# A change to a kernel

A Trainium2 kernel in Tile. Each change is traced through the code before it is run; then its result is given, and at the end why.

## The inputs

The reference program's inputs, by name, type and shape:

~~~text
L0_attn_x: float32 [1, 4096, 256]
L0_attn_Wq: float32 [256, 256]
L0_attn_bq: float32 [256]
L0_attn_Wk: float32 [256, 256]
L0_attn_bk: float32 [256]
L0_attn_Wv: float32 [256, 256]
L0_attn_bv: float32 [256]
L0_attn_Wo: float32 [256, 256]
L0_attn_bo: float32 [256]
L0_attn_dp_w1: float32 [256, 128]
L0_attn_dp_b1: float32 [128]
L0_attn_ln_g: float32 [128]
L0_attn_ln_b: float32 [128]
L0_attn_dp_w2: float32 [128, 1]
L0_attn_dp_b2: float32 [1]
L0_attn_g_w1: float32 [1, 16]
L0_attn_g_b1: float32 [16]
L0_attn_g_w2: float32 [16, 1]
L0_attn_g_b2: float32 [1]
L0_ffn_w_shared_in: float32 [256, 512]
L0_ffn_w_shared_out: float32 [256, 256]
L0_ffn_w1_shared: float32 [256, 512]
L0_ffn_w2: float32 [8, 256, 256]
L0_ffn_w_gate: float32 [256, 8]
L0_ffn_gate_bias: float32 [8]
L0_c: float32 [1, 256]
L0_wmod: float32 [256, 1536]
L1_attn_Wq: float32 [256, 256]
L1_attn_Wk: float32 [256, 256]
L1_attn_Wv: float32 [256, 256]
L1_attn_Wb: float32 [256, 4]
L1_attn_Wgamma: float32 [256, 4]
L1_attn_rot_logit: float32 [4]
L1_attn_conv_q: float32 [256, 4]
L1_attn_conv_k: float32 [256, 4]
L1_attn_conv_v: float32 [256, 4]
L1_attn_o_norm_w: float32 [64]
L1_attn_Wo: float32 [256, 256]
L1_attn_frac_conv_w: float32 [4, 256, 2]
L1_attn_frac_gate_w: float32 [256, 1]
L1_attn_frac_gate_b: float32 [1]
L1_attn_mixer_norm_w: float32 [256]
L1_ffn_weight_q: int8 [256, 256]
L1_ffn_weight_scale: float32 [256]
L1_ffn_bias: float32 [256]
L1_c: float32 [1, 256]
L1_wmod: float32 [256, 1536]
~~~

## The kernel

This version passes the check below. Parts that the changes do not touch are left out, as marked.

~~~python
from contextlib import ExitStack
import concourse.bass as bass
import concourse.tile as tile
from concourse import mybir
from concourse._compat import with_exitstack
F32 = mybir.dt.float32
F32R = mybir.dt.float32r
BF16 = mybir.dt.bfloat16
I8 = mybir.dt.int8
I32 = mybir.dt.int32
AF = mybir.ActivationFunctionType
ALU = mybir.AluOpType
AX = mybir.AxisListType
PSUM = bass.MemoryType.PSUM
P = 128
S = 4096
C = 256
NT = S // P
NB = S // 512
MASKED = -1e30
LN_EPS = 1e-5
V_N = 16 * 17 + 15
AHEAD = 4
HIGH = -4096
ROUND = 12582912.0
K_ID = 0
K_ONE = K_ID + P
K_RANK = K_ONE + 1
K_N = K_RANK + 8
C_QK = 0
C_KQ = C_QK + P
C_N = C_KQ + P
D_INC = 0
D_CH = D_INC + P
D_EYE = D_CH + 4
D_N = D_EYE + 16 * 32
LEAD = 26
RATE = 14 / 15
KEPT = 9
def _constants():
# ... lines 41 to 60 left out
    trig = np.concatenate([np.cos(ang), np.sin(ang)], axis=1).astype(f)
    return {"const_k": k, "const_causal": causal, "const_delta": delta, "const_trig": trig}
def _straightest(low, high):
    path, n = [float(low[0])], len(low) - 1
    while len(path) <= n:
        x, y = len(path) - 1, path[-1]
        least, most, at_least, at_most = -1e9, 1e9, n, n
        for z in range(x + 1, n + 1):
            a, b = (low[z] - y) / (z - x), (high[z] - y) / (z - x)
            if a > most:
                at, slope = at_most, most
                break
            if b < least:
                at, slope = at_least, least
                break
            if a >= least:
                least, at_least = a, z
            if b <= most:
                most, at_most = b, z
        else:
            at, slope = at_least, max(least, 0.0)
        path += [y + slope * (w - x) for w in range(x + 1, at + 1)]
    return path
class _Net:
    def __init__(self, ctx, tc, a, out):
        self.ctx, self.tc, self.nc, self.a, self.out = ctx, tc, tc.nc, a, out
        self.n = 0
    def t(self, pool, shape, tag, dt=F32, bufs=None):
        self.n += 1
        more = {} if bufs is None else {"bufs": bufs}
        return pool.tile(shape, dt, tag=tag, name=f"{tag}_{self.n}", **more)
    def rows(self, pool, vec, n, tag):
        t = self.t(pool, [P, n], tag)
        self.nc.sync.dma_start(out=t, in_=vec.partition_broadcast(P))
        return t
    def cols(self, pool, vec, n, tag):
        t = self.t(pool, [P, n], tag)
        self.nc.sync.dma_start(out=t, in_=vec.rearrange("(k p) -> p k", p=P))
        return t
    def weight(self, pool, w, n, tag):
        t = self.t(pool, [P, 2, n], tag)
        self.nc.sync.dma_start(out=t, in_=w.rearrange("(k p) n -> p k n", p=P))
        return t
    def power(self, pool, src, n, tag):
        r = self.t(pool, [P, n], tag)
        self.nc.gpsimd.tensor_tensor(r, src, self.mhalf[:, 0:n], ALU.pow)
        return r
    def normed(self, pool, x, tag):
        nc = self.nc
# ... lines 110 to 121 left out
    def transposed(self, psum, tag, src, outs, scale, bias):
        nc = self.nc
        for k in range(2):
            ps = self.t(psum, [P, 512], tag)
            for s in range(4):
                nc.tensor.transpose(
                    ps[:, s * P : (s + 1) * P], src[:, s, k * P : (k + 1) * P], self.ident
                )
            nc.scalar.activation(
                outs[k], ps, AF.Identity, bias=bias[:, k : k + 1], scale=scale[:, k : k + 1]
            )
    def mm(self, out, lhsT, rhs, start=True, skip=False):
        self.tc.keep_in_program_order(
            self.nc.tensor.matmul(out, lhsT, rhs, start=start, stop=True, skip_group_check=skip)
        )
    def setup(self):
        nc, a = self.nc, self.a
        self.const = cp = self.ctx.enter_context(self.tc.tile_pool(name="const", bufs=1))
        self.k = self.t(cp, [P, K_N], "k")
        nc.sync.dma_start(out=self.k, in_=a["const_k"])
        self.ident = self.k[:, K_ID : K_ID + P]
        self.identb = self.t(cp, [P, P], "identb", BF16)
        nc.vector.tensor_copy(self.identb, self.ident)
        self.mhalf = self.t(cp, [P, 8], "mhalf")
        nc.vector.memset(self.mhalf, -0.5)
        with self.tc.tile_pool(name="modw", bufs=2) as wp, self.tc.tile_pool(
# ... lines 148 to 150 left out
    def modulation(self, layer, wp, pp):
# ... lines 152 to 161 left out
        ps = self.t(pp, [P, 8], "pc")
        for n, part in enumerate((0, 1, 3, 4)):
            for ch in range(2):
                for k in range(2):
# ... lines 166 to 177 left out
        for part, name in ((2, "ga"), (5, "gb"), (3, "sbr"), (4, "cbr")):
            if layer == 0 and part in (3, 4):
                continue
            pr = self.t(pp, [P, C], "pr")
# ... lines 182 to 188 left out
            elif name == "cbr":
                nc.vector.tensor_scalar(row, pr, 1.0, None, ALU.add)
            else:
                g = self.t(wp, [P, C], "g")
                nc.vector.tensor_copy(g, pr)
# ... lines 194 to 200 left out
            m[name] = row
        return m
    def attention(self):
        nc, tc, a = self.nc, self.tc, self.a
        ap_ = self.ctx_attn
        self.vall = self.t(ap_, [P, NT, V_N], "vall")
        self.kts = [[self.t(ap_, [P, S], f"kt{i}{p}", F32R) for p in range(2)] for i in range(2)]
        for pair in self.kts:
            for kt in pair:
                nc.gpsimd.memset(kt.bitcast(F32), 1.0)
        nc.gpsimd.memset(self.vall, 1.0)
        dp = self.ctx.enter_context(tc.tile_pool(name="halves", bufs=1, space=bass.MemoryType.DRAM))
        self.kd = self.t(dp, [3 * C, S], "kd")
        self.qd = self.t(dp, [3 * C, S], "qd")
        causal = self.t(ap_, [P, C_N], "causal", BF16)
        nc.gpsimd.dma_start(out=causal, in_=a["const_causal"])
        self.masks = []
        for at in (C_QK, C_KQ):
            four = self.t(ap_, [P, 4, P], f"mask{at}", BF16)
            nc.vector.tensor_copy(four, causal[:, at : at + P].unsqueeze(1).to_broadcast([P, 4, P]))
            self.masks.append(four)
        self.mxs = [self.t(ap_, [P, 4, 4, 2 + NB], f"mx{i}") for i in range(2)]
        for m in self.mxs:
            nc.gpsimd.memset(m, MASKED)
        steps = [(0, T) for T in range(4)]
        for g in range(3):
            steps += [(g, 7), (g + 1, 0), (g, 6), (g + 1, 1), (g, 5), (g, 4), (g + 1, 2), (g + 1, 3)]
        self.steps = steps + [(3, T) for T in (7, 6, 5, 4)]
        with ExitStack() as c:
            e = c.enter_context
            self.qp = e(tc.tile_pool(name="q", bufs=AHEAD))
            self.rowp = e(tc.tile_pool(name="rowp", bufs=2))
            self.ps_m = e(tc.tile_pool(name="ps_m", bufs=2, space=PSUM))
            self.order_maxima()
            self.attn_inputs()
            self.pexp = e(tc.tile_pool(name="pexp", bufs=10))
            self.small = e(tc.tile_pool(name="asmall", bufs=2))
            self.ps_e = e(tc.tile_pool(name="ps_e", bufs=3, space=PSUM))
            self.ps_o = e(tc.tile_pool(name="ps_o", bufs=1, space=PSUM))
            self.interleave()
    def order_maxima(self):
        steps = self.steps
        self.halves_of = [2 * (4 * T + 3) for _, T in steps]
        order = []
        for k, n in enumerate(self.halves_of):
            order += [(k, False)] * 3 + ([(k - 1, True)] if k else []) + [(k, False)] * (n - 3)
        order.append((len(steps) - 1, True))
        self.order = order
        self.need = [order.index((k, True)) + 1 for k in range(len(steps))]
        self.first = [order.index((k, False)) for k in range(len(steps))] + [len(order)]
        self.streams, self.q, self.done = {}, {}, 0
    def ahead(self, upto):
        while self.done < upto:
            k, _ = self.order[self.done]
            if k not in self.streams:
                self.streams[k] = iter(self.maxima(*self.steps[k], k))
            next(self.streams[k])()
            self.done += 1
    def interleave(self):
        steps, need, first, order, ahead = self.steps, self.need, self.first, self.order, self.ahead
        start = [sum(self.halves_of[:k]) for k in range(len(steps) + 1)]
        last = {g: max(i for i, step in enumerate(steps) if step[0] == g) for g, _ in steps}
        low, high = [self.done] * (start[-1] + 1), [len(order)] * (start[-1] + 1)
        for k in range(len(steps)):
            for at in range(max(start[k] - 4, 0), len(low)):
                low[at] = max(low[at], need[k])
            for at in range(start[k], start[k + 1] + 1):
                loaded = k + AHEAD - (k > 0 and at < start[k] + 4)
                high[at] = min(high[at], first[min(loaded, len(steps))])
        pace = _straightest(low, [max(h, l) for h, l in zip(high, low)])
        self.load_keys(1)
        values, tail = None, None
        for i, (g, T) in enumerate(steps):
            if i and i + AHEAD - 1 < len(steps):
                self.load_queries(*steps[i + AHEAD - 1])
            for of, at in last.items():
                if at == i - 1 and of + 2 < 4:
                    self.load_keys(of + 2)
            ahead(need[i])
            for n, (logits, made) in enumerate(self.weighted(g, T)):
                for half in range(2):
                    logits[half]()
                    ahead(round(pace[start[i] + 2 * n + half + 1]))
                    if half and tail is not None:
                        tail()
                        tail = None
                    if values is not None:
                        tail = values(half) or tail
                values = made
        values(0)
        values(1)()
    def load_keys(self, g, b=None):
        cols = slice(0, S) if b is None else slice(512 * b, 512 * (b + 1))
        for h in range(4):
            pair, par = divmod(h, 2)
            r = 48 * (4 * g + h)
            self.nc.sync.dma_start(
                out=self.kts[g % 2][pair][64 * par : 64 * par + 48, cols].bitcast(F32),
                in_=self.kd[r : r + 48, cols],
            )
    def load_queries(self, g, T):
        cols = slice(512 * T, 512 * (T + 1))
        qs = [self.t(self.qp, [P, 512], f"q{pair}", F32R) for pair in range(2)]
        for h in range(4):
            pair, par = divmod(h, 2)
            r = 48 * (4 * g + h)
            self.nc.sync.dma_start(
                out=qs[pair][64 * par : 64 * par + 48, :].bitcast(F32), in_=self.qd[r : r + 48, cols]
            )
        self.q[g, T] = qs
    def attn_inputs(self):
        nc, tc, a = self.nc, self.tc, self.a
        m = self.mods[0]
        gate = self.t(self.ctx_attn, [P, NT], "gate")
        with tc.tile_pool(name="aw", bufs=1) as wp, tc.tile_pool(name="ain", bufs=2) as ip, tc.tile_pool(
            name="aps", bufs=4, space=PSUM
        ) as pp:
# ... lines 318 to 343 left out
            for b in range(NB):
                x4 = self.t(ip, [P, 4, C], "x4")
                nc.sync.dma_start(out=x4, in_=xs[:, 4 * b : 4 * b + 4, :])
                self.normed(ip, x4, "a")
                cols = slice(512 * b, 512 * (b + 1))
                hT = self.t(ip, [P, 2, 512], "hT")
                self.transposed(pp, "ps", x4, [hT[:, k, :] for k in range(2)], m["ca"], m["sa"])
# ... lines 351 to 369 left out
                for s2 in range(2):
# ... lines 371 to 377 left out
                    for s in range(2):
                        nc.vector.tensor_tensor(
                            self.values(4 * b + 2 * s2 + s),
                            ps[:, s, :].rearrange("p (h d) -> p h d", d=16),
                            bv.rearrange("p (h d) -> p h d", d=16),
# ... lines 383 to 398 left out
                pd = self.t(pp, [16, 512], "ps")
                nc.tensor.matmul(pd, w2b, gel, start=True, stop=True)
                g16 = self.t(ip, [16, 512], "g16", bufs=1)
                nc.scalar.activation(g16, pd, AF.Gelu, bias=gbias, scale=gw1)
                pg = self.t(pp, [P, 4], "ps")
                for s in range(4):
                    nc.tensor.matmul(
                        pg[:, s : s + 1], g16[:, s * P : (s + 1) * P], gw2, start=True, stop=True
                    )
                nc.vector.tensor_copy(glog[:, 4 * b : 4 * b + 4], pg)
                if 1 <= b <= AHEAD:
                    self.load_queries(*self.steps[b - 1])
                self.ahead(min(self.first[min(b, AHEAD)], self.first[AHEAD] * b // (NB - 1)))
            nc.scalar.activation(gate, glog, AF.Tanh, bias=gb2)
            for n in range(NT):
                v = self.values(n)
                nc.gpsimd.tensor_scalar(v, v, gate[:, n : n + 1], 1.0, ALU.mult, ALU.mult)
    def values(self, n):
        return self.vall[:, n, 0 : 16 * 17].rearrange("p (h d) -> p h d", d=17)[:, :, 0:16]
    def maxima(self, g, T, k):
        nc = self.nc
        kts, qs = self.kts[g % 2], self.q[g, T]
        mx = self.mxs[k % 2]
        pieces = []
        def add(pair, tiles, reduced, masked=False):
            ps = []
            def piece():
                ps.append(self.t(self.ps_m, [P, 2, 512], "m"))
                if masked:
                    for par in range(2):
                        self.mm(
                            ps[0][:, par, :], self.identb, self.masks[0].rearrange("p s k -> p (s k)"), skip=True
                        )
                for s, at, lo, w in tiles:
                    for par in range(2):
                        rows = slice(64 * par, 64 * par + 48)
                        self.mm(
                            ps[0][:, par, at : at + w],
                            qs[pair][rows, s * P : (s + 1) * P],
                            kts[pair][rows, lo : lo + w],
                            start=not masked,
                            skip=masked,
                        )
                reduced(ps[0])
            pieces.append(piece)
        def largest(pair, s, at, w, col):
            def reduced(ps):
                nc.vector.tensor_reduce(
                    mx[:, 2 * pair : 2 * pair + 2, s, col], ps[:, :, at : at + w], AX.X, ALU.max
                )
            return reduced
        def diagonal(pair):
            def reduced(ps):
                nc.vector.tensor_reduce(
                    mx[:, 2 * pair : 2 * pair + 2, :, 0],
                    ps.rearrange("p h (s k) -> p h s k", k=P),
                    AX.X,
                    ALU.max,
                )
            return reduced
        for pair in range(2):
            add(pair, [(s, P * s, 512 * T + P * s, P) for s in range(4)], diagonal(pair), masked=True)
            def both(ps, pair=pair):
                largest(pair, 1, 0, P, 1)(ps)
                largest(pair, 3, P, 3 * P, 1)(ps)
# ... lines 464 to 469 left out
        def halves():
            nm = self.t(self.rowp, [P, 4, 4], "nm")
            nc.vector.tensor_reduce(nm, mx[:, :, :, 0 : 2 + T], AX.X, ALU.max, negate=True)
            hi = pad[:, :, :, 0].rearrange("p s h -> p h s")
            nc.vector.tensor_scalar(hi.bitcast(I32), nm.bitcast(I32), HIGH, None, ALU.bitwise_and)
            nc.vector.tensor_tensor(pad[:, :, :, 1].rearrange("p s h -> p h s"), nm, hi, ALU.subtract)
        last = pieces[-1]
        pieces[-1] = lambda: (last(), halves())
        def queries():
            ps = self.t(self.ps_m, [P, 2, 512], "m")
            for s in range(4):
                self.mm(ps[0:8, 0, s * P : (s + 1) * P], pad[:, s].rearrange("p h z -> p (h z)"), self.ident)
            rows = self.t(self.rowp, [8, 512], "mrow")
            nc.scalar.copy(rows, ps[0:8, 0, :])
            for h in range(4):
                pair, par = divmod(h, 2)
                nc.sync.dma_start(
                    out=qs[pair][64 * par + 48 : 64 * par + 50, :].bitcast(F32), in_=rows[2 * h : 2 * h + 2, :]
                )
        pieces.append(queries)
        return pieces
    def weighted(self, g, T):
        nc = self.nc
        kts, qs = self.kts[g % 2], self.q.pop((g, T))
        po = self.t(self.ps_o, [P, 512], "o")
        units = [((j, 0, 512),) for j in range(4 * T)]
        units.append(tuple((4 * T + r, P * r, P) for r in range(4)))
        units.append(((4 * T, P, 384), (4 * T + 2, 384, P)))
        units.append(((4 * T + 1, 256, 256),))
        def times_values(n, es, half):
            parts, at = [], 0
            for j, lo, w in units[n]:
                parts.append((j, lo, w, at))
                at += w
            if len(parts) == 1:
                j, lo, w, at = parts[0]
                parts = [(j, lo, w // 2, at), (j, lo + w // 2, w // 2, at + w // 2)]
            some = parts[: len(parts) // 2] if half == 0 else parts[len(parts) // 2 :]
            for i, (j, lo, w, at) in enumerate(some):
                for h in range(4):
                    head = 17 * (4 * g + h)
                    self.mm(
                        po[32 * h : 32 * h + 32, lo : lo + w],
                        self.vall[:, j, head : head + 32],
                        es[h][:, at : at + w],
                        start=(n == 0 and i == 0 and half == 0),
                        skip=True,
                    )
            if half == 0 or n + 1 < len(units):
                return None
            ot = self.t(self.small, [P, 512], "ot")
            nc.scalar.copy(ot, po)
            return lambda: self.divided(g, T, ot)
        def logits(n, es, pair):
            masked = n == 4 * T
            pss = [self.t(self.ps_e, [P, 512], "e") for _ in range(2)]
            if masked:
                for ps in pss:
                    self.mm(ps, self.identb, self.masks[1].rearrange("p s k -> p (s k)"), skip=True)
            at = 0
            for j, lo, w in units[n]:
                for par, ps in enumerate(pss):
                    rows = slice(64 * par, 64 * par + 50)
                    self.mm(
                        ps[:, at : at + w],
                        kts[pair][rows, j * P : (j + 1) * P],
                        qs[pair][rows, lo : lo + w],
                        start=not masked,
                        skip=masked,
                    )
                at += w
            for ps in pss:
                e = self.t(self.pexp, [P, 512], "e")
                nc.scalar.activation(e[:, 0:at], ps[:, 0:at], AF.Exp)
                es.append(e)
        for n in range(len(units)):
            es = []
            yield (
                [lambda n=n, es=es, pair=pair: logits(n, es, pair) for pair in range(2)],
                lambda half, n=n, es=es: times_values(n, es, half),
            )
    def divided(self, g, T, ot):
        nc = self.nc
        ps = self.t(self.ps_m, [P, 2, 512], "m")
        pt = ps[:, 0, :].rearrange("p (s h d) -> p s h d", h=4, d=32)
        for s in range(4):
            self.tc.keep_in_program_order(
                nc.tensor.transpose(pt[:, s].rearrange("p h d -> p (h d)"), ot[:, s * P : (s + 1) * P], self.ident)
            )
        rec = self.t(self.small, [P, 4, 4], "rec")
        nc.vector.reciprocal(rec, pt[:, :, :, 16])
        nc.vector.tensor_tensor(
            self.o[:, 4 * T : 4 * T + 4, 64 * g : 64 * (g + 1)].rearrange("p s (h d) -> p s h d", d=16),
            pt[:, :, :, 0:16],
            rec.unsqueeze(3).to_broadcast([P, 4, 4, 16]),
            ALU.mult,
        )
    def mixture(self):
        nc, tc = self.nc, self.tc
        with ExitStack() as c:
            e = c.enter_context
            self.mw = e(tc.tile_pool(name="mw", bufs=1))
            self.ms = e(tc.tile_pool(name="ms", bufs=2))
            self.pa = e(tc.tile_pool(name="mpa", bufs=4, space=PSUM))
            self.pb = e(tc.tile_pool(name="mpb", bufs=4, space=PSUM))
# ... lines 575 to 577 left out
            for b in range(NB):
                ahead = self.before_experts(b + 1) if b + 1 < NB else []
                slots = [0, 0, 1, 2, 3, 5, 7, 7, 9, 10, 10, 11, 12, 13, 14, 15, 16, 17]
                for n, f in enumerate(self.experts(b)):
                    f()
                    while ahead and slots[-len(ahead)] <= n:
                        ahead.pop(0)()
    def halves(self, full, high, low, ordered=True):
        nc = self.nc
        cut = self.t(self.ms, [P, 512], "cut")
        ins = nc.vector.tensor_scalar(cut.bitcast(I32), full.bitcast(I32), HIGH, None, ALU.bitwise_and)
        if ordered:
            self.dv(ins)
        nc.scalar.copy(high, cut)
        nc.gpsimd.tensor_tensor(low, full, cut, ALU.subtract)
    def mixture_weights(self):
# ... lines 594 to 597 left out
        def load(b):
            nc.sync.dma_start(out=self.x[:, 4 * b : 4 * b + 4, :], in_=xs[:, 4 * b : 4 * b + 4, :])
# ... lines 600 to 610 left out
        for name, tag in (("L0_ffn_w_shared_in", "wsi"), ("L0_ffn_w1_shared", "w1s")):
# ... lines 612 to 614 left out
            for k in range(2):
                self.halves(full[:, k], t[:, 0, k], t[:, 1, k], ordered=False)
            w["in"].append(t)
        w["so"] = self.weight(wp, a["L0_ffn_w_shared_out"], C, "wso")
        nc.gpsimd.tensor_tensor(
# ... lines 620 to 623 left out
        for k in range(2):
            for e in range(0, 8, 2):
                es = slice(e, e + 2)
                full = self.t(self.ms, [P, 2, C], "w2f")
                nc.sync.dma_start(
                    out=full,
                    in_=a["L0_ffn_w2"][es, k * P : (k + 1) * P, :].rearrange("e p c -> p e c"),
                )
                nc.vector.tensor_tensor(full, full, gb2, ALU.mult)
                parts = (full, w["2"][:, 0, k, es], w["2"][:, 1, k, es])
                self.halves(*(t.rearrange("p e c -> p (e c)") for t in parts), ordered=False)
        for b in range(1, NB):
            load(b)
    def before_experts(self, b):
# ... lines 638 to 644 left out
        wd = self.t(sp, [P, 4, 8], "wd")
        self.hidden = (hid0, hid1, wd) if b == 0 else self.hidden
        self.following = (hid0, hid1, wd)
        st = self.t(sp, [P, 4, 6], "st")
# ... lines 649 to 652 left out
        def biased(b):
            if b < NB:
                x4 = self.x[:, 4 * b : 4 * b + 4, :]
                nc.gpsimd.tensor_tensor(x4, x4, w["bo"].unsqueeze(1).to_broadcast([P, 4, C]), ALU.add)
        def attended(k):
            ps = self.t(self.pa, [P, 512], "a")
            for s in range(4):
                self.tp(ps[:, s * P : (s + 1) * P], self.o[:, 4 * b + s, k * P : (k + 1) * P], self.ident)
            nc.scalar.copy(oT[:, k, :], ps)
            if k == 0 and b == 0:
                biased(0)
        def projected(half):
            ps = self.t(self.pa, [P, 2, C], "a")
            for s2 in range(2):
                s = 2 * half + s2
                for k in range(2):
                    self.mma(ps[:, s2, :], oT[:, k, s * P : (s + 1) * P], w["o"][:, k, :], k, 2)
            xh = x4[:, 2 * half : 2 * half + 2, :]
            self.dv(nc.vector.tensor_tensor(xh, ps, xh, ALU.add))
            for s in (2 * half, 2 * half + 1):
                self.dv(nc.vector.bn_stats(st[:, s, :], x4[:, s, :]))
        def statistics():
            for s in range(4):
                self.dv(nc.vector.bn_aggr(mv[:, s, :], st[:, s, :]))
            ve = self.t(sp, [P, 4], "ve")
            self.dv(nc.vector.tensor_scalar(ve, mv[:, :, 1], LN_EPS, None, ALU.add))
            nc.gpsimd.tensor_tensor(rs, ve, self.mhalf[:, 0:4], ALU.pow)
            biased(b + 1)
        def applied():
            self.dv(nc.vector.scalar_tensor_tensor(nm, mv[:, :, 0], -1.0, rs, ALU.mult, ALU.mult))
            for s in range(4):
                nc.scalar.activation(
                    xn[:, s, :], x4[:, s, :], AF.Identity, bias=nm[:, s : s + 1], scale=rs[:, s : s + 1]
                )
        def by_channel(k):
            ps = self.t(self.pa, [P, 512], "a")
            for s in range(4):
                self.tp(ps[:, s * P : (s + 1) * P], xn[:, s, k * P : (k + 1) * P], self.ident)
            nc.scalar.activation(
                hT[:, k, :], ps, AF.Identity, bias=m["sb"][:, k : k + 1], scale=m["cb"][:, k : k + 1]
            )
            self.halves(hT[:, k], hs[:, 0, k], hs[:, 1, k])
        def wide(t):
            return t.unsqueeze(2).to_broadcast([P, 4, 8])
        def gate():
            pg = self.t(self.pa, [P, 4, 8], "a")
# ... lines 699 to 708 left out
            ex = self.t(sp, [P, 4, 8], "ex")
            nc.scalar.activation(ex, lg, AF.Exp)
            self.ex = ex
        def chosen():
# ... lines 713 to 720 left out
            for n in range(2):
# ... lines 722 to 725 left out
                self.dv(nc.vector.tensor_tensor(one, one, rank, ALU.mult))
                first = self.t(sp, [P, 4], f"first{n}")
                self.dv(nc.vector.tensor_reduce(first, one, AX.X, ALU.max))
                self.dv(nc.vector.tensor_tensor(one, one, wide(first), ALU.is_equal))
                if n == 0:
                    left = self.t(sp, [P, 4, 8], "left")
                    self.dv(nc.vector.scalar_tensor_tensor(left, one, -2.0, pr, ALU.mult, ALU.add))
                    picked = one
                else:
                    self.dv(nc.vector.tensor_tensor(picked, picked, one, ALU.add))
            self.dv(nc.vector.tensor_tensor(wd, pr, picked, ALU.mult))
        sums = {}
        def hidden(i, hc, second):
            sums[second] = ps = self.t(self.pa, [P, 512], "a")
            cols = slice(second * C + hc * P, second * C + (hc + 1) * P)
            products = [(k, wi, hi) for k in range(2) for wi, hi in ((0, 0), (0, 1), (1, 0))]
            for n, (k, wi, hi) in enumerate(products):
                self.mma(ps, w["in"][i][:, wi, k, cols], hs[:, hi, k, :], n, len(products))
            if not second:
                return
            sl = self.t(sp, [P, 512], "sl")
            nc.scalar.activation(sl, sums[0], AF.Silu)
            if i == 0:
                self.dv(nc.vector.tensor_tensor(hid0[:, hc, :], ps, sl, ALU.mult))
                return
            self.dv(nc.vector.tensor_tensor(sl, ps, sl, ALU.mult))
            self.halves(sl, hid1[:, 0, hc], hid1[:, 1, hc])
# ... lines 753 to 774 left out
        def shared(x, rows):
            ps = self.t(self.pb, [P, C], "b")
            for k in range(2):
                self.mma(ps, hid0[:, k, rows], w["so"][:, k, :], k, 2)
            self.dv(nc.vector.tensor_tensor(x, ps, x, ALU.add))
# ... lines 780 to 801 left out
    def layer1(self):
        nc, tc, a = self.nc, self.tc, self.a
        with ExitStack() as c:
            e = c.enter_context
            self.wp = wp = e(tc.tile_pool(name="lw", bufs=1))
            self.sp = e(tc.tile_pool(name="ls", bufs=2))
            self.kept = e(tc.tile_pool(name="lk", bufs=KEPT))
            self.dp = e(tc.tile_pool(name="ld", bufs=2, space=bass.MemoryType.DRAM))
            self.pf = e(tc.tile_pool(name="lf", bufs=4, space=PSUM))
            self.pw = e(tc.tile_pool(name="lpw", bufs=1, space=PSUM))
# ... lines 812 to 823 left out
            def alone(b):
                while self.solved < b + 1:
                    next(front, None)
                    self.solving()
# ... lines 828 to 831 left out
            for at in back:
# ... lines 833 to 835 left out
                while ahead >= 1.0:
                    next(front, None)
                    ahead -= 1.0
    def stream(self, parts):
        waiting = []
        def later(n, f, quiet=False):
            waiting.append([n, f, quiet])
        def due(step):
            for w in waiting:
                w[0] -= step
            while any(w[0] <= 0 for w in waiting):
                w = next(w for w in waiting if w[0] <= 0)
                waiting.remove(w)
                w[1]()
                if not w[2]:
                    yield None
        for at in parts(later):
            yield at
            yield from due(1)
        while waiting:
            yield from due(1)
    def layer1_weights(self):
# ... lines 858 to 865 left out
        for src, lo, hi in (("Wb", 0, 4), ("Wgamma", 4, 8), ("frac_gate_w", 8, 9)):
# ... lines 867 to 907 left out
        for half in range(2):
# ... lines 909 to 956 left out
        def statistics(ss):
            for s in ss:
                self.dv(nc.vector.bn_stats(st[:, s, :], x4[:, s, :]))
            for s in ss:
                self.dv(nc.vector.bn_aggr(mv[:, s, :], st[:, s, :]))
        def roots():
            ve = self.t(sp, [P, 4], "nve")
            self.dv(nc.vector.tensor_scalar(ve, mv[:, :, 1], LN_EPS, None, ALU.add))
            nc.gpsimd.tensor_tensor(rs, ve, self.mhalf[:, 0:4], ALU.pow)
        def apply():
            self.dv(nc.vector.scalar_tensor_tensor(nm, mv[:, :, 0], -1.0, rs, ALU.mult, ALU.mult))
            self.xn = xn = self.t(sp, [P, 4, C], "nxn", bufs=1)
            for s in range(4):
                nc.scalar.activation(
                    xn[:, s, :], x4[:, s, :], AF.Identity, bias=nm[:, s : s + 1], scale=rs[:, s : s + 1]
                )
        return [lambda: statistics((0, 1)), lambda: statistics((2, 3)), roots, apply]
    def tp(self, out, src, ident):
        self.tc.keep_in_program_order(self.nc.tensor.transpose(out, src, ident))
    def dv(self, ins):
        self.tc.keep_in_program_order(ins)
    def mma(self, out, lhsT, rhs, k, n):
        self.tc.keep_in_program_order(
            self.nc.tensor.matmul(out, lhsT, rhs, start=(k == 0), stop=(k == n - 1))
        )
# ... lines 982 to 1024 left out
        for par in range(2):
# ... lines 1026 to 1058 left out
        by = [self.t(sp, [P, 8, 32, 2], f"by{z}", bufs=1) for z in range(2)]
# ... lines 1060 to 1075 left out
        def turned():
            t = self.t(sp, [P, 8, 64], "turned", bufs=1)
            self.dv(
                nc.vector.tensor_tensor(t[:, :, 0:32], by[0][:, :, :, 0], by[1][:, :, :, 1], ALU.subtract)
            )
            self.dv(nc.vector.tensor_tensor(t[:, :, 32:64], by[1][:, :, :, 0], by[0][:, :, :, 1], ALU.add))
            self.dv(nc.vector.tensor_tensor(rot8, rot8, t, ALU.add))
            kept["sq"] = t
            nc.scalar.activation(t, rot8, AF.Square)
# ... lines 1085 to 1131 left out
        def mixed():
            self.dv(nc.vector.scalar_tensor_tensor(mixer, mixer, rg, w["gmw"], ALU.mult, ALU.mult))
            x = self.x[:, 4 * b + s, :]
            nc.gpsimd.tensor_tensor(x, mixer, x, ALU.add)
# ... lines 1136 to 1142 left out
        ps = [self.t(self.pf, [P, 2, 2, P], "f") for _ in range(2)]
# ... lines 1144 to 1156 left out
    def products(self, n, later):
# ... lines 1158 to 1161 left out
        ps = [self.t(self.pf, [P, 2, P], "f") for _ in range(2)]
        for pair in range(2):
# ... lines 1164 to 1166 left out
        L = self.t(sp, [P, 4, P], "L", bufs=1)
        for par in range(2):
# ... lines 1169 to 1178 left out
    def solve(self, b, later):
        nc, sp, w, Ls = self.nc, self.sp, self.w, self.Ls
        T = self.t(sp, [P, 16, 32], "T", bufs=1)
        nc.scalar.copy(T.rearrange("p m r -> p (m r)"), w["masks"][:, D_EYE:])
        def column(j):
# ... lines 1184 to 1194 left out
            self.dv(nc.vector.tensor_tensor(below, below, step[:, 0:m, 0:n], ALU.subtract))
        def last():
            column(30)
            dU = self.t(self.dp, [4, 4, 4, 32, 32], "dU")
# ... lines 1199 to 1210 left out
        def begin():
            self.columns = [lambda j=j: column(j) for j in range(30)] + [last]
        later(8, begin, quiet=True)
    def solving(self, n=2):
        for f in self.columns[:n]:
            f()
        self.columns = self.columns[n:]
# ... lines 1218 to 1238 left out
    def from_inverse(self, n):
        nc, kept = self.nc, self.tiles[n]
        U = self.U[n % 6]
        ps = self.t(self.pf, [P, 4, P], "f")
# ... lines 1243 to 1303 left out
        ps = [self.t(self.pf, [P, 2, P], "f") for _ in range(2)]
        for pair in range(2):
# ... lines 1306 to 1311 left out
        for par, ps in enumerate(ps):
# ... lines 1313 to 1317 left out
        po = self.t(self.pw, [P, 2, 512], "o")
# ... lines 1319 to 1358 left out
    def normed_outputs(self, n):
        nc, kept = self.nc, self.tiles[n]
        o = kept["o"]
        self.dv(
            nc.vector.tensor_tensor(
                o.rearrange("p (a b) d -> p b a d", b=2),
                kept.pop("po")[:, :, 0:128].rearrange("p b (a d) -> p b a d", d=64),
                kept.pop("ro").rearrange("p (a b) -> p b a", b=2).unsqueeze(3).to_broadcast([P, 2, 2, 64]),
                ALU.mult,
            )
        )
    def outputs_by_channel(self, n):
        nc, kept = self.nc, self.tiles[n]
        ps = self.t(self.pf, [P, 2, P], "f")
        for k in range(2):
            self.tp(ps[:, k, :], kept["o"][:, 2 * k : 2 * k + 2, :].rearrange("p h d -> p (h d)"), self.ident)
        oT = self.t(self.sp, [P, 2, P], "oT")
        nc.scalar.copy(oT, ps)
        kept["oT"] = oT
    def projected(self, n):
        kept = self.tiles[n]
        kept["px"] = ps = self.t(self.pf, [P, C], "f")
        for k in range(2):
            self.mma(ps, kept["oT"][:, k, :], self.w["o"][:, k, :], k, 2)
    def added(self, n):
        nc, sp, kept = self.nc, self.sp, self.tiles[n]
        x = self.x[:, n, :]
        self.dv(nc.vector.tensor_tensor(x, kept.pop("px"), x, ALU.add))
        st = self.t(sp, [P, 6], "yst")
        kept["mv"] = mv = self.t(sp, [P, 2], "ymv")
        self.dv(nc.vector.bn_stats(st, x))
        self.dv(nc.vector.bn_aggr(mv, st))
        ve = self.t(sp, [P, 1], "yve")
        nc.gpsimd.tensor_scalar(ve, mv[:, 1:2], LN_EPS, None, ALU.add)
        kept["rs"] = self.power(sp, ve, 1, "yrs")
    def moved(self, n):
        nc, sp, kept, m = self.nc, self.sp, self.tiles[n], self.mods[1]
        x = self.x[:, n, :]
        kept["y"] = y = self.t(sp, [P, C], "y", bufs=1)
        mean = kept.pop("mv")[:, 0:1]
        self.dv(nc.vector.scalar_tensor_tensor(y, x, mean, m["cbr"], ALU.subtract, ALU.mult))
        self.dv(nc.vector.scalar_tensor_tensor(y, y, kept.pop("rs"), m["sbr"], ALU.mult, ALU.add))
        nc.gpsimd.tensor_tensor(x, x, self.w["bgo"], ALU.add)
        am = self.t(sp, [P, 1], "am")
        self.dv(nc.vector.tensor_reduce(am, y, AX.X, ALU.max, apply_absolute_value=True))
        kept["xs"] = xs = self.t(sp, [P, 1], "xs", bufs=3)
        self.dv(nc.vector.tensor_scalar(xs, am, 1e-6, 1.0 / 127.0, ALU.max, ALU.mult))
    def rounded(self, n):
        nc, sp, kept = self.nc, self.sp, self.tiles[n]
        y = kept.pop("y")
        rq = self.t(sp, [P, 1], "rq")
        self.dv(nc.vector.reciprocal(rq, kept["xs"]))
        self.dv(nc.vector.tensor_scalar(y, y, rq, -128.0, ALU.mult, ALU.max))
        self.dv(nc.vector.tensor_scalar(y, y, 127.0, ROUND, ALU.min, ALU.add))
        kept["xq"] = xq = self.t(sp, [P, C], "xq", BF16)
        self.dv(nc.vector.tensor_scalar(xq, y, ROUND, None, ALU.subtract))
    def rounded_by_channel(self, n):
        nc, kept = self.nc, self.tiles[n]
        ps = self.t(self.pf, [P, 2, P], "f", BF16)
        for k in range(2):
            self.tp(ps[:, k, :], kept["xq"][:, k * P : (k + 1) * P], self.identb)
        kept["xT"] = xT = self.t(self.sp, [P, 2, P], "xT", BF16)
        nc.scalar.copy(xT, ps)
    def multiplied(self, n):
        kept = self.tiles[n]
        kept["pz"] = ps = self.t(self.pf, [P, C], "f")
        for k in range(2):
            self.mma(ps, kept["xT"][:, k, :], self.w["qT"][:, k, :], k, 2)
    def stored(self, n):
        nc, kept = self.nc, self.tiles.pop(n)
        x = self.x[:, n, :]
        z = self.t(self.sp, [P, C], "z", bufs=1)
        self.dv(
            nc.vector.scalar_tensor_tensor(z, kept["pz"], kept["xs"], self.w["wsg"], ALU.mult, ALU.mult)
        )
        nc.gpsimd.tensor_tensor(x, x, z, ALU.add)
        nc.sync.dma_start(out=self.out.rearrange("o (n p) c -> n p (o c)", p=P)[n], in_=x)
@with_exitstack
def two_layers(ctx: ExitStack, tc: tile.TileContext, a: dict, out: bass.AP):
    net = _Net(ctx, tc, a, out)
    net.setup()
    with tc.tile_pool(name="heads", bufs=1) as hp:
        net.o = net.t(hp, [P, NT, C], "o")
        with tc.tile_pool(name="attn", bufs=1) as ap_:
            net.ctx_attn = ap_
            net.attention()
        xp = ctx.enter_context(tc.tile_pool(name="x", bufs=1, side="right"))
        net.x = net.t(xp, [P, NT, C], "x")
        net.mixture()
    net.layer1()
_OUTS = [((1, S, C), "float32")]
def kernel(**inputs):
# ... lines 1451 to 1456 left out
    for name, v in given.items():
# ... lines 1458 to 1461 left out
        args[name] = nc.dram_tensor(
# ... lines 1463 to 1465 left out
    out = nc.dram_tensor("out_0_dram", shape, mybir.dt.from_np(_np.dtype(dtype)), kind="ExternalOutput").ap()
# ... lines 1467 to 1471 left out
~~~

## The check

Each version is built for the chip and then run in the instruction-level simulator with its race detector on. The run must end, and the outputs must be finite and agree with the reference within bounds. A version can fail by a data race, a semaphore race, a deadlock, NaN or inf, wrong values, a read of memory that it has not written, or a refusal by the build. The simulator fills memory that was never written with NaN and refuses most reads of bytes that still belong to an earlier tile. Tile gives a tile its slot at its first write; tiles of one tag take their slots in the order in which the code first writes them, while other ready work may be reordered; a deadlock over slots is found when the kernel is built.

## Change 1, to the kernel above

~~~diff
--- before.py
+++ after.py
@@ -233,7 +233,7 @@
             self.ps_m = e(tc.tile_pool(name="ps_m", bufs=2, space=PSUM))
             self.order_maxima()
             self.attn_inputs()
-            self.pexp = e(tc.tile_pool(name="pexp", bufs=10))
+            self.pexp = e(tc.tile_pool(name="pexp", bufs=16))
             self.small = e(tc.tile_pool(name="asmall", bufs=2))
             self.ps_e = e(tc.tile_pool(name="ps_e", bufs=3, space=PSUM))
             self.ps_o = e(tc.tile_pool(name="ps_o", bufs=1, space=PSUM))
@@ -248,7 +248,7 @@
         self.order = order
         self.need = [order.index((k, True)) + 1 for k in range(len(steps))]
         self.first = [order.index((k, False)) for k in range(len(steps))] + [len(order)]
-        self.streams, self.q, self.done = {}, {}, 0
+        self.streams, self.q, self.done, self.strip = {}, {}, 0, 1
     def ahead(self, upto):
         while self.done < upto:
             k, _ = self.order[self.done]
@@ -269,7 +269,8 @@
                 high[at] = min(high[at], first[min(loaded, len(steps))])
         pace = _straightest(low, [max(h, l) for h, l in zip(high, low)])
         self.load_keys(1)
-        values, tail = None, None
+        ready, coming, credit, tails, made = [], [], 0.0, [], 0
+        self.strip = 1
         for i, (g, T) in enumerate(steps):
             if i and i + AHEAD - 1 < len(steps):
                 self.load_queries(*steps[i + AHEAD - 1])
@@ -277,18 +278,50 @@
                 if at == i - 1 and of + 2 < 4:
                     self.load_keys(of + 2)
             ahead(need[i])
-            for n, (logits, made) in enumerate(self.weighted(g, T)):
-                for half in range(2):
-                    logits[half]()
-                    ahead(round(pace[start[i] + 2 * n + half + 1]))
-                    if half and tail is not None:
-                        tail()
-                        tail = None
-                    if values is not None:
-                        tail = values(half) or tail
-                values = made
-        values(0)
-        values(1)()
+            for n, (logits, values) in enumerate(self.weighted(g, T)):
+                for h in range(4):
+                    logits(h)
+                    credit += len(values) / 4
+                    made += 1
+                    if h == 3:
+                        coming += values
+                    if made % 3:
+                        continue
+                    ahead(round(pace[start[i] + 2 * n + (h + 1) // 2]))
+                    for _ in range(len(tails)):
+                        tails.pop(0)()
+                    some = ready[: int(credit)]
+                    credit -= len(some)
+                    tails += self.times_values(some)
+                    ready = ready[len(some) :] + coming
+                    coming = []
+        for f in tails + self.times_values(ready + coming):
+            f()
+    def times_values(self, some):
+        tails = []
+        while some:
+            step, j, lo, at, es, first, last = some.pop(0)
+            g, T = step
+            w = P
+            if first:
+                self.po = self.t(self.ps_o, [P, 512], "o")
+            po = self.po
+            while not last and some and some[0][0] is step and some[0][1:4] == (j, lo + w, at + w):
+                w, last = w + P, some.pop(0)[6]
+            for h in range(4):
+                head = 17 * (4 * g + h)
+                self.mm(
+                    po[32 * h : 32 * h + 32, lo : lo + w],
+                    self.vall[:, j, head : head + 32],
+                    es[h][:, at : at + w],
+                    start=first,
+                    skip=True,
+                )
+            if last:
+                ot = self.t(self.small, [P, 512], "ot")
+                self.nc.scalar.copy(ot, po)
+                tails.append(lambda g=g, T=T, ot=ot: self.divided(g, T, ot))
+        return tails
     def load_keys(self, g, b=None):
         cols = slice(0, S) if b is None else slice(512 * b, 512 * (b + 1))
         for h in range(4):
@@ -429,8 +462,9 @@
                         self.mm(
                             ps[0][:, par, :], self.identb, self.masks[0].rearrange("p s k -> p (s k)"), skip=True
                         )
+                strips = (1 - self.strip, self.strip)
                 for s, at, lo, w in tiles:
-                    for par in range(2):
+                    for par in strips:
                         rows = slice(64 * par, 64 * par + 48)
                         self.mm(
                             ps[0][:, par, at : at + w],
@@ -491,63 +525,48 @@
     def weighted(self, g, T):
         nc = self.nc
         kts, qs = self.kts[g % 2], self.q.pop((g, T))
-        po = self.t(self.ps_o, [P, 512], "o")
+        step = (g, T)
         units = [((j, 0, 512),) for j in range(4 * T)]
         units.append(tuple((4 * T + r, P * r, P) for r in range(4)))
         units.append(((4 * T, P, 384), (4 * T + 2, 384, P)))
         units.append(((4 * T + 1, 256, 256),))
-        def times_values(n, es, half):
-            parts, at = [], 0
-            for j, lo, w in units[n]:
-                parts.append((j, lo, w, at))
-                at += w
-            if len(parts) == 1:
-                j, lo, w, at = parts[0]
-                parts = [(j, lo, w // 2, at), (j, lo + w // 2, w // 2, at + w // 2)]
-            some = parts[: len(parts) // 2] if half == 0 else parts[len(parts) // 2 :]
-            for i, (j, lo, w, at) in enumerate(some):
-                for h in range(4):
-                    head = 17 * (4 * g + h)
-                    self.mm(
-                        po[32 * h : 32 * h + 32, lo : lo + w],
-                        self.vall[:, j, head : head + 32],
-                        es[h][:, at : at + w],
-                        start=(n == 0 and i == 0 and half == 0),
-                        skip=True,
-                    )
-            if half == 0 or n + 1 < len(units):
-                return None
-            ot = self.t(self.small, [P, 512], "ot")
-            nc.scalar.copy(ot, po)
-            return lambda: self.divided(g, T, ot)
-        def logits(n, es, pair):
+        pss = {}
+        def logits(n, es, h):
             masked = n == 4 * T
-            pss = [self.t(self.ps_e, [P, 512], "e") for _ in range(2)]
-            if masked:
-                for ps in pss:
-                    self.mm(ps, self.identb, self.masks[1].rearrange("p s k -> p (s k)"), skip=True)
+            if h % 2 == 0 or not masked:
+                for h2 in (h, h + 1)[: 1 + masked]:
+                    pss[h2] = self.t(self.ps_e, [P, 512], "e")
+                    if masked:
+                        self.mm(
+                            pss[h2], self.identb, self.masks[1].rearrange("p s k -> p (s k)"), skip=True
+                        )
+            pair, par = divmod(h, 2)
+            rows = slice(64 * par, 64 * par + 50)
+            ps = pss.pop(h)
             at = 0
             for j, lo, w in units[n]:
-                for par, ps in enumerate(pss):
-                    rows = slice(64 * par, 64 * par + 50)
-                    self.mm(
-                        ps[:, at : at + w],
-                        kts[pair][rows, j * P : (j + 1) * P],
-                        qs[pair][rows, lo : lo + w],
-                        start=not masked,
-                        skip=masked,
-                    )
+                self.mm(
+                    ps[:, at : at + w],
+                    kts[pair][rows, j * P : (j + 1) * P],
+                    qs[pair][rows, lo : lo + w],
+                    start=not masked,
+                    skip=masked,
+                )
                 at += w
-            for ps in pss:
-                e = self.t(self.pexp, [P, 512], "e")
-                nc.scalar.activation(e[:, 0:at], ps[:, 0:at], AF.Exp)
-                es.append(e)
-        for n in range(len(units)):
-            es = []
-            yield (
-                [lambda n=n, es=es, pair=pair: logits(n, es, pair) for pair in range(2)],
-                lambda half, n=n, es=es: times_values(n, es, half),
-            )
+            self.strip = par
+            e = self.t(self.pexp, [P, 512], "e")
+            nc.scalar.activation(e[:, 0:at], ps[:, 0:at], AF.Exp)
+            es.append(e)
+        for n, unit in enumerate(units):
+            es, values, at = [], [], 0
+            for j, lo, w in unit:
+                for q in range(0, w, P):
+                    first = n == 0 and at == 0
+                    values.append((step, j, lo + q, at, es, first, False))
+                    at += P
+            if n + 1 == len(units):
+                values[-1] = (*values[-1][:6], True)
+            yield lambda h, n=n, es=es: logits(n, es, h), values
     def divided(self, g, T, ot):
         nc = self.nc
         ps = self.t(self.ps_m, [P, 2, 512], "m")
~~~

### Trace

**Step 1. The hunks.**
- Pool `pexp` (tag "e", [128, 512] fp32, 2,048 bytes a partition): `bufs` 10 to 16.
- `order_maxima`: new `self.strip = 1`.
- `interleave`, head: new `ready`, `coming`, `credit`, `tails`, `made`.
- `interleave`, loop: logits issued per head; every third head calls `ahead`, the tails and the new `times_values`, which touches `ps_o` tag "o", `vall`, the `es` tiles and `asmall` tag "ot".
- `maxima`: the two `par` matmuls go in the order `strips`; banks of tag "m" unchanged.
- `weighted`: `po` and the old `times_values` removed; `ps_e` tiles taken per head; `values` is a list of 128-column chunks.

**Step 2. Space.** PSUM stays at 4 + 3 + 1 = 8 banks. In SBUF `pexp` grows from 20,480 to 32,768 bytes. Printed tiles live at that time: `vall` 36,736, `kts` 65,536, `o` 32,768, masks and `causal` 2,560, `mxs` 1,280, `q` 16,384, `mrow` 4,096, `pexp` 32,768, `ot` 4,096. The sum is 196,224. The Trainium skill, "SBUF — State Buffer", gives about 208 KiB usable, or 212,992 bytes. About 16 KiB remain for the small tiles and for the constants of `setup` and `modulation`, which are partly left out. The printed lines give no refusal.

**Step 3. `strips`.** `self.strip` is set in `order_maxima`, before `attn_inputs` runs any piece. It is 0 or 1, so `(1 - self.strip, self.strip)` holds both values. Each `par` writes `ps[0][:, par, ...]`, a bank of its own, so swapping the order changes no sum and brings no two row tiles into one bank.

**Step 4. `logits`.** For an unmasked unit `(h, h + 1)[:1]` takes one tile per head. For the masked unit, h = 0 takes tiles 0 and 1 and seeds both with the mask matmul; h = 1 skips the `if` and pops `pss[1]`; h = 2 and 3 repeat this. At most two tiles are held open against three slots. Can the second `start=True` matmul of unit `((4T, P, 384), (4T+2, 384, P))` spoil the first? The Trainium skill, "PSUM — Partial Sum Buffer", says a starting matmul clears the written bits of the bank and not the data. Columns 0:384 keep their values, and nothing accumulates onto them. `es` is appended in head order, so `es[h]` is the right tile.

**Step 5. The `pace` index.** The largest index in step i is `start[i] + 2n + 2` with n = 4T + 2, which equals `start[i + 1]`. `pace` has `start[-1] + 1` entries, so the index is in range.

**Step 6. One call of `times_values`.** `first` holds only for n = 0, at = 0. Its matmuls clear the bits of the bank on quadrant h; later chunks overwrite cleared columns and then add. A merge needs `(j, lo + w, at + w)` to match. A new unit restarts at `at = 0` while `at + w` is at least 128, so two different `es` lists never merge. A single pass over the chunks would give the right sums.

**Step 7. Does `ready` advance?** The lines are:

`some = ready[: int(credit)]`, `credit -= len(some)`, `tails += self.times_values(some)`, `ready = ready[len(some) :] + coming`.

Inside the callee, `while some:` runs `some.pop(0)` on the very list object the caller holds, until it is empty. The second `len(some)` is therefore 0, and `ready[0:]` drops nothing. By hand for step (0, 0), whose units have 4, 4 and 2 chunks:
- made 3: credit 3, `ready` empty.
- made 6: credit 6, `some` empty; `ready` becomes unit 0.
- made 9: credit 8.5, `some` is 4 chunks, credit 4.5; `ready` becomes unit 0 plus unit 1, 8 chunks.
- made 12: credit 6, `some` is unit 0 again and 2 chunks of unit 1, credit 0; `ready` has 10 chunks.
- made 15, step (0, 1): credit 3, `some` is the first 3 chunks of step (0, 0) once more.

From then on at most 3 credits arrive per call and the whole part is spent, so every middle call repeats the head of the list and takes a fresh `po`, since chunk 0 has `first`. The chunk with `last` is the tenth and is never reached, so `tails` stays empty. The closing `self.times_values(ready + coming)` handles every chunk of all 32 steps.

**Step 8. What that does to tag "e" of `pexp`.** The number of tiles is 4 heads × 4 groups × Σ(4T + 3) = 16 × 136 = 2,176. Each is read by a matmul in the closing call, so none is released before it. Step (0, 0) takes 12 slots and unit 0 of step (0, 1) takes the other 4. The `activation` for tile 17, unit 1, h = 0, has no slot.

Can the closing matmuls run early and free one? They go through `self.mm`, which applies `keep_in_program_order`, and are written after all logits matmuls. Logits 17, 18 and 19 fill the three `ps_e` slots; their readers are the Exp activations 17 to 19, whose outputs share a tag and are first written in code order, behind the stalled 17th. Logits 20 needs a `ps_e` slot and stands before the closing matmuls. The cycle is: Exp 17 needs a `pexp` slot, the slot needs a closing matmul, that matmul follows logits 20, and logits 20 needs Exp 17 to free its bank.

**Step 9. The closing loop.** `tails + self.times_values(...)` is evaluated in full before any `f()`. It writes 32 "ot" tiles into 2 slots, and their readers, the transposes of `divided`, are kept in order behind all value matmuls. The third `nc.scalar.copy(ot, po)` has no slot, the single `po` slot is not freed, and the fourth step's matmuls stall ahead of those transposes. This is a second cycle, later than the first.

**Step 10. Values, had it run.** The closing call starts each step with `first` on a new `po` and covers each chunk once, so the repeated early matmuls would only be wasted work. No NaN or wrong sum competes with the cycle.

**Step 11. Weighing.** Steps 2 to 6 close. The emptied `some` keeps all 2,176 exponent tiles alive against 16 slots, on every schedule, and the "ot" cycle ranks behind it. A space refusal could come only from lines left out and is not supported by the printed sum. The forecast is a deadlock over slots, found when the kernel is built.

Verdict before the run: it deadlocks (chance of passing: 2 in 100).

### Result

The version deadlocked.

~~~text
DeadlockException: Deadlock detected!
Tile q0_537_2330 (needed by I-2332, InstDMACopy from kernel.py::340) is waiting for a slot of tag 'q0' of pool 'q' (bufs=4); all of that tag's slots are held by q0_182_761, q0_235_1002, q0_283_1212, q0_457_2020.
Tile q1_538_2331 (needed by I-2334, InstDMACopy from kernel.py::340) is waiting for a slot of tag 'q1' of pool 'q' (bufs=4); all of that tag's slots are held by q1_183_762, q1_236_1003, q1_284_1213, q1_458_2021.
Tile e_469_2057 (needed by I-2058, InstActivation from kernel.py::558) is waiting for a slot of tag 'e' of pool 'pexp' (bufs=16); all of that tag's slots are held by e_433_1922, e_434_1928, e_437_1938, e_438_1944, e_440_1949, e_442_1954, e_444_1959, e_446_1964, e_448_1968, e_451_1989, e_453_1993, e_455_1997, e_460_2028, e_462_2032, e_464_2036, e_467_2053.
Tile e_475_2080 (needed by I-2081, InstMatmult from kernel.py::135) is waiting for a slot of tag 'e' of pool 'ps_e' (bufs=3); all of that tag's slots are held by e_468_2055, e_470_2059, e_473_2076.
If the tiles on a line above must be live at the same time, raise bufs= for their tag or give some of them another tag.
  line 1486, in kernel: with tile.TileContext(nc) as tc:
~~~

## Trying a fix

Steps 7 and 8 found this: `some.pop(0)` empties the caller's list, so `ready` never advances. Tag "e" of `pexp` has all 16 slots held while e_469 waits; e_475 lacks a `ps_e` slot, q0_537 and q1_538 wait behind. The caller must pass a copy.

~~~diff
--- before.py
+++ after.py
@@ -293,5 +293,5 @@
                     some = ready[: int(credit)]
                     credit -= len(some)
-                    tails += self.times_values(some)
+                    tails += self.times_values(list(some))
                     ready = ready[len(some) :] + coming
                     coming = []
~~~

With `some` intact, `ready` drops what was multiplied. Credit always covers every completed chunk, so each call empties `ready`; a unit is read at most five heads after completion, leaving about nine exponent tiles live against 16. Each call finishes at most one step, so the "ot" cycle of step 9 goes too. Remaining risk: SBUF space in left-out lines and values or hazards that the deadlock hid; both look small. Chance of passing: 88 in 100.

The patched version passed the check.

The patched version passed; it was not run on a chip. The patch cures the fault: chunks once multiplied leave `ready`, so the "e" tiles are released as the loop runs. It gives up no overlap and no part of the change. The closing call passes a fresh list from `ready + coming`, so no other printed call needs mending. A copy is one cure and not the only one: taking `len(some)` before the call, or a callee that does not pop, would also let `ready` advance. The order in `strips` and the 16 slots were not tested alone.

## Why change 1 failed

The rule is Python's: a list argument is the caller's own object, and a callee that pops from it shortens what the caller measures afterwards. A pool slot comes back only after its tile's last use, so a queue that never advances pins its tiles. Before the change, `values(half)` read each `es` one unit after its logits, within 10 slots, and the shared `es` lists were only appended to and read.

The cycle lies in the kernel's own dependencies and slot counts, together with the matmul order that `self.mm` keeps.

On a chip. The build stops while the instructions are being ordered, so no program exists and nothing reaches a chip.

The trace in hindsight. Step 7 found the emptied `some`, and step 8 traced the cycle over `pexp` and `ps_e` that the message lists; it did not name the waits on `q0` and `q1`. Step 2 could not total the left-out tiles of `setup` and `modulation`; the patched version keeps 16 slots in `pexp` and passes, so they fit. The second cycle of step 9, over tag "ot", is not in the message. In the patched version `ready` advances, so only the last step's `ot` is written in the closing call, and that cycle is absent. Step 10 describes a run that the deadlock prevented.

To carry over. When a change passes a work list to a helper that alters it, check whether the caller reads the list or its length afterwards. Then count how many tiles of each tag stay live until their last use, against `bufs`.
